# A change to a kernel

A Trainium2 kernel in Tile. Each change is traced through the code before it is run; then its result is given, and at the end why.

## The inputs

From the reference program:

~~~python
kernel_name = 'mk_adaln_ffn_d2_seqx_r8_230b3b'
~~~

The reference program's inputs, by name, type and shape:

~~~text
x: float32 [8, 256, 128]
itok_B_0_2: int32 [8]
itok_B_0_8: int32 [8]
L0_cond_W1: float32 [128, 32]
L0_cond_b1: float32 [32]
L0_cond_v: float32 [32]
L0_ffn_gate_weight: float32 [8, 128]
L0_ffn_w1: float32 [8, 512, 128]
L0_ffn_b1: float32 [8, 512]
L0_ffn_w2: float32 [8, 128, 512]
L0_ffn_b2: float32 [8, 128]
L1_cond_W1: float32 [10, 128, 32]
L1_cond_b1: float32 [10, 32]
L1_cond_W2: float32 [10, 32, 128]
L1_cond_b2: float32 [10, 128]
L1_cond_gamma: float32 [10, 128]
L1_cond_beta: float32 [10, 128]
L1_ffn_gate_w: float32 [128, 8]
L1_ffn_w1: float32 [8, 128, 512]
L1_ffn_b1: float32 [8, 512]
L1_ffn_w2: float32 [8, 512, 128]
L1_ffn_b2: float32 [8, 128]
L1_ffn_gamma: float32 [128]
L1_ffn_beta: float32 [128]
~~~

## The kernel

This version passes the check below. Parts that the changes do not touch are left out, as marked.

~~~python
import itertools
from collections import deque
from contextlib import ExitStack
import concourse.bass as bass
import concourse.tile as tile
from concourse import mybir
from concourse.masks import make_identity
from concourse._compat import with_exitstack
F32 = mybir.dt.float32
I32 = mybir.dt.int32
BF16 = mybir.dt.bfloat16
AF = mybir.ActivationFunctionType
ALU = mybir.AluOpType
AX = mybir.AxisListType
SYNC = mybir.DependencyInfo(mybir.DependencyClass.Sync, mybir.DependencyReason.DATA)
SP, PE, DVE = mybir.EngineType.SP, mybir.EngineType.PE, mybir.EngineType.DVE
ACT, POOL = mybir.EngineType.Activation, mybir.EngineType.Pool
PSUM = bass.MemoryType.PSUM
DRAM = bass.MemoryType.DRAM
B, S, D = 8, 256, 128
P = 128
NT = B * S // P
NG = 4
GT = NT // NG
GN = GT * P
UNITS = [(0, 0, 4), (1, 0, 4), (2, 0, 4), (3, 0, 2), (3, 2, 2)]
NU = len(UNITS)
SLOTS = {2: 17, 3: 21, 4: 39}
E, HC = 8, 4
A = 32
LANE = 64
NL = 10
KTH = 4 * 128 * 6 - 1
NEG = -1.0e30
LN_EPS = 1.0e-5
NSCR = 15
RCAP = NT * P
ROWS = E * RCAP
ROW_BITS = 15
RW = D + 2
NSLOT = SLOTS[NU - 1]
SURE = 36
EARLY = 6
SETTLED = max(SLOTS[NU - 2] + E, 4 * EARLY + E - 1)
NOWHERE = 1 << 20
SEARCH = 16
SEARCH_GAP = 3
CHAIN_GAP = 5
GATES_GAP = 16
DRAIN = 4
LEAD = 5
PRIMED = 3
AHEAD = 2
# ... lines 54 to 60 left out
C_LG = C_B21 + E
C_LB = C_LG + 1
NCOL = C_LB + 1
XW = D + E + 1
def halves(u):
    g, o, nt = UNITS[u]
    b = (g * GT + o) // 2
    return (b, b + 1) if nt == GT else (b, b)
@with_exitstack
def tile_adaln_ffn_d2(ctx: ExitStack, tc: tile.TileContext, x, ptype, lang, cols, b1v,
# ... lines 71 to 73 left out
    const = ctx.enter_context(tc.tile_pool(name="const", bufs=1))
    first = ctx.enter_context(tc.tile_pool(name="first", bufs=E))
    keep = ctx.enter_context(tc.tile_pool(name="keep", bufs=NG))
    work = ctx.enter_context(tc.tile_pool(name="work", bufs=2))
    small = ctx.enter_context(tc.tile_pool(name="small", bufs=4))
    dram = ctx.enter_context(tc.tile_pool(name="dram", bufs=1, space=DRAM))
    psb = ctx.enter_context(tc.tile_pool(name="psb", bufs=4, space=PSUM))
    psy = ctx.enter_context(tc.tile_pool(name="psy", bufs=2, space=PSUM))
    pss = ctx.enter_context(tc.tile_pool(name="pss", bufs=2, space=PSUM))
    xg, xp = [], []
    for g in range(NG):
        xg.append(keep.tile([P, GT, XW], F32, tag="xg", name=f"xg{g}"))
        xp.append(work.tile([P, 2, S], F32, tag="scr", name=f"xp{g}", bufs=NSCR))
    ptb = const.tile([P, B], I32, name="ptb")
    lgi = const.tile([P, B], I32, name="lgi")
    col = const.tile([P, NCOL], F32, name="col")
    bva = const.tile([A, 2], F32, name="bva")
    ident = const.tile([P, P], F32, name="ident")
    beginning = ExitStack()
    beginning.enter_context(tc.manual_schedule(engines={PE, DVE, ACT, POOL}))
    ones = const.tile([P, P], F32, name="ones")
    nc.vector.memset(ones, 1.0)
    make_identity(nc, ident)
    used = const.tile([P, E], F32, name="used")
    nc.vector.memset(used, 0.0)
    nc.gpsimd.dma_start(out=bva, in_=b1v)
    nc.gpsimd.dma_start(out=col, in_=cols)
    nc.gpsimd.dma_start(out=ptb, in_=ptype.partition_broadcast(P))
    for g in range(NG):
        for i, queue in enumerate((nc.sync, nc.scalar)):
            queue.dma_start(out=xp[g][:, i, :], in_=xv[g, i].rearrange("p u d -> p (u d)"))
    nc.sync.dma_start(out=lgi, in_=lang.partition_broadcast(P))
    for g in range(NG):
        for i in range(2):
            nc.sync.dma_start(out=xg[g][:, 2 * i:2 * i + 2, :D], in_=xv[g, i])
    w10s, w20s = [], []
    for e in range(E):
        t = first.tile([P, HC * P], F32, tag="w1", name=f"w10_{e}")
        nc.sync.dma_start(out=t, in_=w10[e])
        w10s.append(t)
        t = first.tile([P, HC, D], F32, tag="w2", name=f"w20_{e}")
        nc.sync.dma_start(out=t, in_=w20[e])
        w20s.append(t)
    for g in range(NG):
        nc.gpsimd.memset(xg[g][:, :, XW - 1:], 1.0)
    of_tile = const.tile([P, 2, 2], F32, name="of_tile")
# ... lines 120 to 123 left out
    hide = work.tile([P, HC, GN], F32, tag="hT", name="hide")[:, :3, :]
    nc.vector.memset(hide, 0.0)
    for i, (sign, keeps) in enumerate(((-1, ALU.is_ge), (1, ALU.is_ge), (1, ALU.not_equal))):
        nc.gpsimd.affine_select(out=hide[:, i, :], in_=hide[:, i, :],
                                pattern=[[sign, 2], [-sign, 2], [-2 * sign, P]], compare_op=keeps, fill=NEG,
                                base=0, channel_multiplier=2 * sign)
    at_home = const.tile([P, B], F32, name="at_home")
    nc.gpsimd.memset(at_home, NEG)
    nc.gpsimd.affine_select(out=at_home, in_=at_home, pattern=[[-A, NG], [-1, 2]], compare_op=ALU.is_equal, fill=0.0,
                            base=0, channel_multiplier=1)
    jrow = const.tile([P, 2], F32, name="jrow")
    nc.gpsimd.iota(jrow, pattern=[[1, 2]], base=0, channel_multiplier=2,
                   allow_small_or_imprecise_dtypes=True)
    ptf = const.tile([P, B], F32, name="ptf")
    nc.gpsimd.tensor_copy(ptf, ptb)
    e0 = const.tile([P, B], F32, name="e0")
    nc.gpsimd.tensor_scalar(e0, ptf, 0.0, None, ALU.is_equal)
    e1 = const.tile([P, B], F32, name="e1")
    nc.gpsimd.tensor_scalar(e1, ptf, 1.0, None, ALU.is_equal)
    kind = const.tile([P, B], I32, name="kind")
    nc.gpsimd.tensor_scalar(ptf, e0, -2.0, 2.0, ALU.mult, ALU.add)
    nc.gpsimd.tensor_tensor(ptf, ptf, e1, ALU.subtract)
    nc.gpsimd.tensor_copy(kind, ptf)
    lws, las, lgs = [], [], []
    langs = [nc.values_load(lgi[0:1, b:b + 1], engines=(SP,), min_val=0, max_val=NL - 1,
                            skip_runtime_bounds_check_because="a language's number") for b in range(B)]
    for u, (g, o, nt) in enumerate(UNITS):
        la = const.tile([LANE + A + 1, D + 1], F32, name=f"lw2_{u}")
        las.append(la)
        for i, b in enumerate(halves(u)):
            if nt == GT or not i:
                t = const.tile([P, A], F32, name=f"lw1_{b}")
                nc.sync.dma_start(out=t, in_=lw1[bass.ds(langs[b] * P, P), :])
                lws.append(t)
            nc.sync.dma_start(out=la[i * LANE:i * LANE + A + 1, :], in_=lw2[bass.ds(langs[b] * (A + 1), A + 1), :])
            if nt == GT or not i:
                t = const.tile([P, 2 * D], F32, name=f"lgb_{b}")
                nc.sync.dma_start(out=t, in_=lgb[bass.ds(langs[b], 1), :].rearrange("o w -> (o w)").partition_broadcast(P))
                lgs.append(t)
    logit = const.tile([P, E, NT], F32, name="logit")
    xT, poolT, resid, gd0 = {}, {}, {}, {}
    done = set()
    def scratch(name):
        return work.tile([P, 2, S], F32, tag="scr", name=name, bufs=NSCR)
    front = work.tile([P, HC, GN], F32, tag="hT", name="front").rearrange("p c n -> p (c n)")
    fwd, bwd, top = (front[:, GN + i * S:GN + (i + 1) * S] for i in range(3))
    nc.gpsimd.memset(fwd[:, 0:1], NEG)
    nc.gpsimd.memset(bwd[:, S - 1:], NEG)
    idle = pss.tile([P, GN], F32, tag="sm", name="idle")
    def pass_time(n, weights, rhs):
        for _ in range(n):
            nc.tensor.matmul(idle[:, :rhs.shape[1]], lhsT=weights, rhs=rhs, start=True, stop=True)
    pass_time(7, ones, ones)
    vw = small.tile([P, 2, A], F32, tag="sl", name="vw", bufs=1)
    nc.vector.memset(vw, 0.0)
    bv = const.tile([P, 2], F32, name="bv")
    def turned_tokens(g):
        tp = psb.tile([P, GT, P], F32, tag="big", name=f"xTp{g}")
        for t in range(GT):
            nc.tensor.transpose(tp[:, t, :], xp[g][:, t // 2, t % 2 * P:(t % 2 + 1) * P], ident)
        xT[g] = keep.tile([P, GN], F32, tag="xT", name=f"xT{g}")
        nc.scalar.copy(xT[g], tp.rearrange("p t d -> p (t d)"))
    units, inner, gps = {}, {}, {}
    def products(g):
        units[g] = psb.tile([P, P], F32, tag="big", name=f"units{g}")
        for t in range(GT):
            nc.tensor.matmul(units[g][t * A:(t + 1) * A, :], lhsT=col[:, C_W1:C_W1 + A],
                             rhs=xT[g][:, t * P:(t + 1) * P], start=True, stop=True)
    def bent(g):
        inner[g] = const.tile([P, P], F32, name=f"inner{g}")
        nc.scalar.activation(inner[g], units[g], AF.Tanh, bias=bv[:, 0:1])
    def gate_logits(g, some=range(GT)):
        if g not in gps:
            space = (psb, "big") if g < 2 else (psy, "y")
            gps[g] = space[0].tile([P, GT, P], F32, tag=space[1], name=f"g0p{g}")
        for t in some:
            nc.tensor.matmul(gps[g][:, t, :], lhsT=xT[g][:, t * P:(t + 1) * P], rhs=col[:, :P], start=True, stop=True)
        if GT - 1 in some and g < 2:
            taken(g)
    def taken(g):
        nc.scalar.copy(xg[g][:, :, D:D + E], gps[g][:, :, C_G0:C_G0 + E])
    sp = pss.tile([P, S], F32, tag="sm", name="scp")
    def scores(groups):
        for u in range(2):
            for g in groups:
                nc.tensor.matmul(sp[g * A:(g + 1) * A, :].rearrange("b (p u) -> b p u", u=2)[:, :, u],
                                 lhsT=vw[:, u, :], rhs=inner[g], start=True, stop=True)
    turned_tokens(0)
    pass_time(1, ones, ones)
    turned_tokens(1)
    bvp = psy.tile([P, 2], F32, tag="y", name="bvp")
    for t in range(GT):
        nc.tensor.matmul(bvp[t * A:(t + 1) * A, :], lhsT=ident[:A, :A], rhs=bva, start=True, stop=True)
    nc.vector.tensor_copy(bv, bvp)
    nc.vector.tensor_scalar(vw[:, :, :2], of_tile, bv[:, 1:2], None, ALU.mult)
    products(0)
    bent(0)
    turned_tokens(2)
    products(1)
    bent(1)
    turned_tokens(3)
    products(2)
    bent(2)
    gate_logits(0, range(2))
    scores(range(2))
    products(3)
    bent(3)
    gate_logits(0, range(2, GT))
    out8 = const.tile([P, 3], F32, name="out8")
    for i, flag in enumerate((e0, e1)):
        own = small.tile([P, B], F32, tag="own", name=f"own{i}", bufs=2)
        nc.vector.tensor_tensor(own, flag, at_home, ALU.mult)
        nc.vector.tensor_reduce(out8[:, i:i + 1], own, AX.X, ALU.add)
    nc.vector.tensor_tensor(out8[:, 2:3], out8[:, 0:1], out8[:, 1:2], ALU.add)
    apart = nc.vector.tensor_scalar(out8[:, 2:3], out8[:, 2:3], -1.0, NEG, ALU.mult, ALU.add)
    cnt = const.tile([P, 2, B], F32, name="cnt")
    for jt in range(2):
        c1 = small.tile([P, 2], F32, tag="c1", name=f"c1_{jt}")
        nc.vector.tensor_scalar(c1[:, 0:1], jrow[:, jt:jt + 1], float(2 - S), None, ALU.add)
        nc.vector.tensor_scalar(c1[:, 1:2], jrow[:, jt:jt + 1], -1.0, 1.0, ALU.mult, ALU.add)
        nc.vector.tensor_scalar(cnt[:, jt, :], e0, c1[:, 0:1], float(S - 1), ALU.mult, ALU.add)
        nc.vector.scalar_tensor_tensor(cnt[:, jt, :], e1, c1[:, 1:2], cnt[:, jt, :], ALU.mult, ALU.add)
    scores(range(2, NG))
    slp = psy.tile([P, NG, 2, 2], F32, tag="y", name="slp")
    for g in range(NG):
        nc.tensor.matmul(slp[:, g], lhsT=inner[g], rhs=vw[:, :, :2],
                         start=True, stop=True)
    sl = const.tile([P, NG, 2, 2], F32, name="sl")
    nc.scalar.copy(sl, slp)
    gate_logits(1)
    pass_time(2, ident, xT[0][:, :S])
    nc.vector.tensor_tensor_scan(fwd[:, 1:], sp[:, :S - 1], out8[:, 1:2].to_broadcast([P, S - 1]), NEG,
                                 ALU.max, ALU.add)
    nc.vector.tensor_tensor_scan(bwd[:, S - 2::-1], sp[:, :0:-1], out8[:, 0:1].to_broadcast([P, S - 1]), NEG,
                                 ALU.max, ALU.add)
    nc.vector.scalar_tensor_tensor(fwd, sp, out8[:, 2:3], fwd, ALU.add, ALU.max)
    nc.vector.tensor_tensor(top.rearrange("b (u p) -> b p u", u=2), fwd.rearrange("b (p u) -> b p u", u=2),
                            bwd.rearrange("b (p u) -> b p u", u=2), ALU.max)
    tops = [psb.tile([P, 2, S], F32, tag="big", name=f"top{g}") for g in range(NG)]
    for i in range(2):
        for g in range(NG):
            quadrant = slice(g * A, (g + 1) * A)
            nc.tensor.matmul(tops[g][:, i, :], lhsT=ident[quadrant, g * A + i:g * A + i + 1].to_broadcast([A, P]),
                             rhs=top[quadrant, :], start=True, stop=True)
    for g in range(2, NG):
        gate_logits(g)
    masks = {}
    def probs(b):
        g, i = b // 2, b % 2
        m = scratch(f"probs{b}")
        table = nc.values_load(kind[0:1, b:b + 1], engines=(DVE,), min_val=0, max_val=2,
                               skip_runtime_bounds_check_because="2 - 2 e0 - e1, of flags")
        nc.vector.tensor_tensor(m, hide[:, bass.ds(table, 1), :].rearrange("p k (t j) -> p (k t) j", t=2),
                                tops[g][:, i, :].unsqueeze(1).to_broadcast([P, 2, S]), ALU.subtract)
        for lt in range(2):
            nc.scalar.activation(m[:, lt, :], m[:, lt, :], AF.Exp, bias=sl[:, g, lt, i:i + 1])
        masks[b] = m
    pooled = {}
    def pool(b, space):
        m, g, i = masks[b], b // 2, b % 2
        pp = space[0].tile([P, 2, XW], F32, tag=space[1], name=f"poolp{b}")
        for jt in range(2):
            for lt in range(2):
                nc.tensor.matmul(pp[:, jt, :], lhsT=m[:, lt, jt * P:(jt + 1) * P], rhs=xg[g][:, 2 * i + lt, :],
                                 start=(lt == 0), stop=(lt == 1))
        pooled[b] = pp
    def scaled(b):
        pp = pooled[b]
        rs = small.tile([P, 2], F32, tag="rs", name=f"rs{b}")
        nc.vector.tensor_tensor(rs, pp[:, :, XW - 1], cnt[:, :, b], ALU.mult)
        nc.vector.reciprocal(rs, rs)
        pooled[b] = scratch(f"pooled{b}")[:, :, :D]
        nc.vector.tensor_tensor(pooled[b], pp[:, :, :D], rs.unsqueeze(2).to_broadcast([P, 2, D]), ALU.mult)
        nc.vector.tensor_tensor(logit.rearrange("p e t -> p t e")[:, 2 * b:2 * b + 2, :], pp[:, :, D:D + E],
                                rs.unsqueeze(2).to_broadcast([P, 2, E]), ALU.mult)
    def turned(g, space):
        tp = space[0].tile([P, GT, P], F32, tag=space[1], name=f"poolTp{g}")
        for t in range(GT):
            nc.tensor.transpose(tp[:, t, :], pooled[2 * g + t // 2][:, t % 2, :], ident)
        poolT[g] = keep.tile([P, GN], F32, tag="poolT", name=f"poolT{g}")
        nc.vector.tensor_copy(poolT[g], tp.rearrange("p t d -> p (t d)"))
        done.add(("pool", g))
    for b in range(B):
        probs(b)
        if b < 2:
            taken(b + 2)
    BIG, Y, SM = (psb, "big"), (psy, "y"), (pss, "sm")
    pool(0, SM)
    pool(1, SM)
    pool(2, Y)
# ... lines 314 to 322 left out
    def poolings():
        pool(7, SM)
        for b in (2, 3, 7):
            scaled(b)
        yield
        yield
        for g in range(1, NG):
            turned(g, SM)
            yield
            yield
    nhalf = const.tile([P, GT], F32, name="nhalf")
    begin = nc.gpsimd.memset(nhalf, -0.5)
    tc.add_manual_dep(begin.ins, apart.ins.name, SYNC, reason="leaves the vector engine its port until then")
    rank = const.tile([P, E], F32, name="rank")
    nc.gpsimd.iota(rank, pattern=[[-1, E]], base=E, channel_multiplier=0,
                   allow_small_or_imprecise_dtypes=True)
    tri = const.tile([P, P], BF16, name="tri")
    nc.gpsimd.memset(tri, 1.0)
    nc.gpsimd.affine_select(out=tri, in_=tri, pattern=[[1, P]], compare_op=ALU.is_gt, fill=0.0,
                            base=0, channel_multiplier=-1)
    one16 = const.tile([P, P], BF16, name="one16")
    nc.gpsimd.memset(one16, 1.0)
    eoff = const.tile([P, E], F32, name="eoff")
    nc.gpsimd.iota(eoff, pattern=[[RCAP, E]], base=0, channel_multiplier=0,
                   allow_small_or_imprecise_dtypes=True)
    dest = const.tile([P, 2, NT], I32, name="dest")
    nc.gpsimd.iota(dest.rearrange("p s (n t) -> p s n t", t=2), pattern=[[1, 2], [4 * P, B], [2, 2]], base=0,
                   channel_multiplier=4)
    full = const.tile([P, NT], F32, name="full")
    nc.gpsimd.iota(full, pattern=[[P, NT]], base=P, channel_multiplier=0,
                   allow_small_or_imprecise_dtypes=True)
    begun = const.tile([P, NT], F32, name="begun")
    nc.gpsimd.iota(begun, pattern=[[P, NT]], base=1, channel_multiplier=0,
                   allow_small_or_imprecise_dtypes=True)
    upto = const.tile([P, E, E], F32, name="upto")
    nc.gpsimd.memset(upto, 1.0)
    nc.gpsimd.affine_select(out=upto, in_=upto, pattern=[[1, E], [-1, E]], compare_op=ALU.is_ge, fill=0.0,
                            base=0, channel_multiplier=0)
    kth = const.tile([P, NSLOT], F32, name="kth")
    nc.gpsimd.iota(kth, pattern=[[1, NSLOT]], base=0, channel_multiplier=0,
                   allow_small_or_imprecise_dtypes=True)
    empty = work.tile([P, GT, RW], F32, tag="zr", name="empty", bufs=4)
    nc.gpsimd.memset(empty, 0.0)
    steps = const.tile([P, SEARCH + 1, 3], I32, name="steps")
    nc.gpsimd.memset(steps, 0)
    half = SEARCH - 2
    nc.gpsimd.tensor_copy(steps[:, half + 1, :], kth[:, 1:4])
    nc.gpsimd.tensor_scalar(steps[:, half, :], kth[:, 1:4], 2.0, None, ALU.mult)
    known = 1
    while known < half + 1:
        n = min(known, half + 1 - known)
        nc.gpsimd.tensor_scalar(steps[:, half + 1 - known - n:half + 1 - known, :], steps[:, half + 1 - n:half + 1, :],
                                float(4 ** known), None, ALU.mult)
        known += n
    nowhere = const.tile([P, GT], F32, name="nowhere")
    nc.gpsimd.memset(nowhere, float(NOWHERE))
    has = [const.tile([LANE + A + 1, S], F32, name=f"ha{i}") for i in range(2)]
    for ha in has:
# ... lines 381 to 383 left out
    b2p = pss.tile([E, P], F32, tag="sm", name="b2p")
    nc.tensor.transpose(b2p, col[:, C_B21:C_B21 + E], ident)
    b2r = const.tile([E, P], F32, name="b2r")
    nc.vector.tensor_copy(b2r, b2p)
    def rows_to_dram(src, n, name):
        tp = pss.tile([P, P], F32, tag="sm", name=f"gTp_{name}")
        nc.tensor.transpose(tp[:n, :], src, ident)
        ts = work.tile([P, P], F32, tag="gT", name=f"gT_{name}")
        nc.vector.tensor_copy(ts[:n, :], tp[:n, :])
        d = dram.tile([n, P], F32, name=f"gd_{name}")
        nc.gpsimd.dma_start(out=d, in_=ts[:n, :])
        return d
    def threshold():
        lflat = logit.rearrange("p e t -> p (e t)")
        def below(values, name):
            n = values.shape[1]
            c = small.tile([P, 3], BF16, tag="kc", name=f"kc_{name}")
            for i in range(n):
                flags = small.tile([P, P], BF16, tag="flags", name=f"fl_{name}_{i}", bufs=2)
                with nc.allow_low_precision("counts up to 128, which bf16 holds exactly"):
                    nc.vector.tensor_scalar(flags, lflat, values[:, i:i + 1], None, ALU.is_lt, ALU.add,
                                            accum_out=c[:, i:i + 1])
            tot = pss.tile([P, 3], F32, tag="sm", name=f"kt_{name}")
            nc.tensor.matmul(tot[:, :n], lhsT=one16, rhs=c[:, :n], start=True, stop=True)
            return tot[:, :n]
        tot = below(steps.bitcast(F32)[:, SEARCH, 0:1], "s")
        found = small.tile([P, 1], I32, tag="found", name="found_s")
        nc.vector.tensor_scalar(found, tot, float(KTH), -1.0, ALU.is_gt, ALU.mult)
        for k, low in enumerate((*range(29, 0, -2), 0)):
            n = 3 if low else 1
            trial = small.tile([P, 3], I32, tag="tr", name=f"tr_{low}")[:, :n]
            nc.vector.tensor_scalar(trial, steps[:, k, :n], found, None, ALU.bitwise_xor)
            for _ in range(SEARCH_GAP if k else 0):
                yield
            tot = below(trial.bitcast(F32), str(low))
            ok = small.tile([P, 3], F32, tag="ok", name=f"ok_{low}")[:, :n]
            up = small.tile([P, 1], F32, tag="up", name=f"up_{low}")
            nc.vector.tensor_scalar(ok, tot, float(KTH), None, ALU.is_le, ALU.add, accum_out=up)
            bits = small.tile([P, 1], I32, tag="bits", name=f"bits_{low}")
            nc.vector.tensor_scalar(bits, up, float(1 << low), None, ALU.mult)
            after = small.tile([P, 1], I32, tag="found", name=f"found_{low}")
            nc.vector.tensor_tensor(after, found, bits, ALU.bitwise_xor)
            found = after
        gate = const.tile([P, P], F32, name="gate")
# ... lines 428 to 431 left out
    def tokens_first(src, nt, name):
        tp = pss.tile([P, GT, P], F32, tag="sm", name=name)
        for t in range(nt):
            nc.tensor.transpose(tp[:, t, :], src[:, t * P:(t + 1) * P], ident)
        return tp[:, :nt, :]
    def normed(src, dst, name):
        nt = src.shape[1]
        mv = small.tile([P, GT, 2], F32, tag="mv", name=f"mv_{name}")
        for t in range(nt):
            st = small.tile([P, 6], F32, tag="st", name=f"st_{name}_{t}")
# ... lines 442 to 445 left out
        ve = small.tile([P, GT], F32, tag="ve", name=f"ve_{name}")[:, :nt]
        nc.vector.tensor_scalar(ve, mv[:, :nt, 1], LN_EPS, None, ALU.add)
        rstd = small.tile([P, GT], F32, tag="rstd", name=f"rstd_{name}")[:, :nt]
        nc.gpsimd.tensor_tensor(rstd, ve, nhalf[:, :nt], ALU.pow)
        yield
        for t in range(nt):
            nc.vector.tensor_scalar(dst[:, t, :], src[:, t, :], mv[:, t, 0:1], rstd[:, t:t + 1],
                                    ALU.subtract, ALU.mult)
            if t == 1:
                yield
    def over_experts(v):
        return v.unsqueeze(2).to_broadcast([P, v.shape[1], E])
    def top_one(v, name):
        nt = v.shape[1]
        mx = small.tile([P, GT], F32, tag="mx", name=f"mx_{name}")[:, :nt]
        nc.vector.tensor_reduce(mx, v, AX.X, ALU.max)
        s = small.tile([P, GT, E], F32, tag="s", name=f"s_{name}")[:, :nt, :]
        nc.vector.tensor_tensor(s, v, over_experts(mx), ALU.is_equal)
        nc.vector.tensor_tensor(s, s, rank.unsqueeze(1).to_broadcast([P, nt, E]), ALU.mult)
        ms = small.tile([P, GT], F32, tag="ms", name=f"ms_{name}")[:, :nt]
        nc.vector.tensor_reduce(ms, s, AX.X, ALU.max)
        oh = small.tile([P, GT, E], F32, tag="oh", name=f"oh_{name}")[:, :nt, :]
        nc.vector.tensor_tensor(oh, s, over_experts(ms), ALU.is_equal)
        return oh, mx
    xs = dram.tile([ROWS + GT * P, RW], F32, name="xs")
    ys = dram.tile([2 * NT * P, D], F32, name="ys")
    last, lists, scatters, tiles = [None], {}, [], []
    holding = const.tile([P, E], F32, name="holding")
    b2d = dram.tile([E, P], F32, name="b2d")
    b2all = const.tile([P, E, D], F32, name="b2all")
    w21 = const.tile([P, E, HC * D], F32, name="w21")
    nc.gpsimd.tensor_copy(empty.bitcast(I32)[:, :, D], nowhere)
    nc.sync.dma_start(out=b2d, in_=b2r)
    for e in range(E):
        nc.sync.dma_start(out=w21[:, e, :], in_=w21d[e].rearrange("p c d -> p (c d)"))
    nc.sync.dma_start(out=b2all.rearrange("p e d -> p (e d)"),
                      in_=b2d.rearrange("e d -> (e d)").partition_broadcast(P))
    rows = xs.rearrange("(p m t) c -> p m (t c)", p=P, t=GT)
    nc.sync.dma_start(out=rows, in_=empty.rearrange("p t c -> p (t c)").unsqueeze(1).to_broadcast(list(rows.shape)))
    def cumulated(f, name):
        shape = [P, 2, E, E]
        c3 = small.tile(shape, F32, tag="c3", name=f"c3_{name}", bufs=1)
        nc.vector.tensor_tensor(c3, upto.unsqueeze(1).to_broadcast(shape), f.unsqueeze(2).to_broadcast(shape), ALU.mult)
        cf = small.tile([P, 2, E], F32, tag="cf", name=f"cf_{name}", bufs=2)
        nc.vector.tensor_reduce(cf, c3, AX.X, ALU.add)
        nc.vector.tensor_scalar(cf[:, 1, :], cf[:, 1, :], cf[:, 0, E - 1:], None, ALU.add)
        return cf
    def tiles_of(counts, edges, name, f=None):
        c2 = small.tile([P, E, NT], F32, tag="c2", name=f"c2_{name}", bufs=1)
        nc.vector.tensor_tensor(c2, counts.unsqueeze(2).to_broadcast([P, E, NT]),
                                edges.unsqueeze(1).to_broadcast([P, E, NT]), ALU.is_ge)
        if f is None:
            f = small.tile([P, E], F32, tag="f", name=f"nf_{name}", bufs=2)
        nc.vector.tensor_reduce(f, c2, AX.X, ALU.add)
        return f
    def listed(f, cf, first, k0, k1, name):
        n = k1 - k0
        shape = [P, n, 2 * E]
        past = small.tile(shape, F32, tag="past", name=f"past_{name}", bufs=1)
        nc.vector.tensor_tensor(past, kth[:, :n].unsqueeze(2).to_broadcast(shape),
                                cf.rearrange("p i e -> p (i e)").unsqueeze(1).to_broadcast(shape), ALU.is_ge)
        ek = small.tile([P, n], F32, tag="ek", name=f"ek_{name}", bufs=1)
        nc.vector.tensor_reduce(ek, past, AX.X, ALU.add)
        nc.vector.scalar_tensor_tensor(ek, past[:, :, E - 1], -float(E), ek, ALU.mult, ALU.add)
        step = small.tile([P, 2 * E], F32, tag="step", name=f"step_{name}", bufs=1)
        fl = first.rearrange("p i e -> p (i e)")
        nc.vector.tensor_tensor(step[:, :2 * E - 1], fl[:, :2 * E - 1], fl[:, 1:], ALU.subtract)
        nc.vector.tensor_copy(step[:, 2 * E - 1:], fl[:, 2 * E - 1:])
        nc.vector.tensor_tensor(step, step, f.rearrange("p i e -> p (i e)"), ALU.add)
        nc.vector.tensor_tensor(past, past, step.unsqueeze(1).to_broadcast(shape), ALU.mult)
        row = small.tile([P, n], F32, tag="row", name=f"row_{name}", bufs=1)
        nc.vector.tensor_reduce(row, past, AX.X, ALU.add)
        nc.vector.tensor_tensor(row, kth[:, :n], row, ALU.subtract)
        nc.vector.tensor_scalar(row, row, fl[:, 0:1], None, ALU.add)
        nc.vector.tensor_scalar(row, row, float(P), None, ALU.mult)
        nc.vector.scalar_tensor_tensor(row, ek, float(RCAP), row, ALU.mult, ALU.add)
        nc.vector.tensor_scalar(row, row, float(ROWS), None, ALU.min)
        nc.vector.tensor_scalar(ek, ek, float(E - 1), None, ALU.min)
        rows = const.tile([P, 2, n], I32, name=f"rows_{name}")
        nc.vector.scalar_tensor_tensor(rows[:, 0, :], ek, float(1 << ROW_BITS), row, ALU.mult, ALU.add)
        nc.vector.tensor_copy(rows[:, 1, :], ek)
        return rows
    def adapt(u, acc):
        g, o, nt = UNITS[u]
        n, t0 = nt * P, g * GT + o
        batches = range(t0 // 2, (t0 + nt) // 2)
        x2T = work.tile([P, GN], F32, tag="x2T", name=f"x2T{u}")[:, :n]
        nc.vector.tensor_tensor(x2T, acc, xT[g][:, o * P:o * P + n], ALU.add)
        yield
        fp = tokens_first(acc, nt, f"fp{u}")
        x2 = work.tile([P, GT, D], F32, tag="x2", name=f"x2_{u}")[:, :nt, :]
# ... lines 537 to 539 left out
        hp = psb.tile([LANE + A, S], F32, tag="big", name=f"adp{u}")[:, :m]
        ha = has[u % 2][:, :m]
        for i, b in enumerate(halves(u)):
            nc.tensor.matmul(hp[lanes[i], :], lhsT=lws[b], rhs=x2T[:, i * m:(i + 1) * m], start=True, stop=True)
        for lane in lanes:
            nc.vector.tensor_scalar(ha[lane, :], hp[lane, :], las[u][lane, D:D + 1], 0.0, ALU.add, ALU.max)
        yield
        yield
        dps = [psb.tile([P, 2, D], F32, tag="big", name=f"dp{u}_{i}") for i in range(2)]
        for t in range(nt // 2):
            for i, lane in enumerate(lanes):
                rows = slice(lane.start, lane.stop + 1)
                nc.tensor.matmul(dps[i][:, t, :], lhsT=ha[rows, t * P:(t + 1) * P], rhs=las[u][rows, :D],
                                 start=True, stop=True)
        z = work.tile([P, GT, D], F32, tag="xr", name=f"xr{u}")[:, :nt, :]
        for i in range(2):
# ... lines 556 to 560 left out
        for i, b in enumerate(batches):
            zb = z[:, 2 * i:2 * i + 2, :]
            nc.vector.tensor_tensor(zb, zb, lgs[b][:, :D].unsqueeze(1).to_broadcast([P, 2, D]), ALU.mult)
            nc.vector.tensor_tensor(zb, zb, lgs[b][:, D:].unsqueeze(1).to_broadcast([P, 2, D]), ALU.add)
            yield
        zr = [work.tile([P, GT, RW], F32, tag="zr", name=f"zr{u}_{s}", bufs=4)[:, :nt, :] for s in range(2)]
        zn = zr[0][:, :, :D]
        yield from normed(z, zn, f"f{u}")
        if nt == GT:
            resid[g] = keep.tile([P, GT, D], F32, tag="xT", name=f"resid{g}")
        elif not o:
            resid[g] = const.tile([P, GT, D], F32, name=f"resid{g}")
# ... lines 573 to 579 left out
        zp = psb.tile([P, GT, P], F32, tag="big", name=f"znp{u}")[:, :nt, :]
        for t in range(nt):
            nc.tensor.transpose(zp[:, t, :], zn[:, t, :], ident)
        if nt == GT:
            zt = keep.tile([P, GN], F32, tag="poolT", name=f"znT{u}")
        else:
            zt = work.tile([P, n], F32, tag="znT", name=f"znT{u}", bufs=1)
        nc.vector.tensor_scalar(zt, zp.rearrange("p t d -> p (t d)"), col[:, C_LG:C_LG + 1],
                                col[:, C_LB:C_LB + 1], ALU.mult, ALU.add)
        yield
        yield
        if nt == GT:
            lq = pss.tile([P, P], F32, tag="sm", name=f"l1q{u}")
            for t in range(nt):
                nc.tensor.matmul(lq[t * A:(t + 1) * A, :], lhsT=col[:, C_G1:C_G1 + A], rhs=zt[:, t * P:(t + 1) * P],
                                 start=True, stop=True)
            ls = work.tile([P, P], F32, tag="gT", name=f"l1s{u}")
            nc.vector.tensor_copy(ls, lq)
            yield
            yield
            lp = pss.tile([P, GT, A], F32, tag="sm", name=f"l1p{u}")
            nc.tensor.transpose(lp.rearrange("p t c -> p (t c)"), ls, ident)
            lp = lp[:, :, :E]
        else:
            lp = pss.tile([P, GT, E], F32, tag="sm", name=f"l1p{u}")[:, :nt, :]
            for t in range(nt):
                nc.tensor.matmul(lp[:, t, :], lhsT=zt[:, t * P:(t + 1) * P], rhs=col[:, C_G1:C_G1 + E],
                                 start=True, stop=True)
        lg = small.tile([P, GT, E], F32, tag="ex", name=f"lg{u}")[:, :nt, :]
        nc.vector.tensor_copy(lg, lp)
        oh1, l1 = top_one(lg, f"p{u}")
        yield
        rest = small.tile([P, GT, E], F32, tag="ex2", name=f"rest{u}")[:, :nt, :]
# ... lines 613 to 615 left out
        th = small.tile([P, GT], F32, tag="den", name=f"th{u}")[:, :nt]
        nc.vector.tensor_tensor(th, l1, l2, ALU.subtract)
        nc.scalar.activation(th, th, AF.Tanh, scale=0.5)
        sel = small.tile([P, GT, E], BF16, tag="sel", name=f"sel{u}")[:, :nt, :]
        nc.vector.tensor_tensor(sel, oh1, oh2, ALU.add)
        sofar = small.tile([P, GT + 1, E], BF16, tag="sofar", name=f"sofar{u}", bufs=2)[:, :nt + 1, :]
# ... lines 622 to 630 left out
        kp = pss.tile([P, GT + 1, E], F32, tag="sm", name=f"kp{u}")[:, :nt + 1, :]
        flat = kp.rearrange("p t e -> p (t e)")
        nc.tensor.matmul(flat, lhsT=one16, rhs=sofar.rearrange("p t e -> p (t e)"), start=True, stop=False)
        nc.tensor.matmul(flat[:, :nt * E], lhsT=tri, rhs=sel.rearrange("p t e -> p (t e)"), start=False, stop=True)
        for s in range(2):
            nc.vector.tensor_scalar(zr[s][:, :, D + 1], th, 0.5 - s, 0.5, ALU.mult, ALU.add)
        yield
        at = small.tile([P, GT, E], F32, tag="at", name=f"at_{u}")[:, :nt, :]
        nc.vector.tensor_tensor(at, kp[:, :nt, :], eoff.unsqueeze(1).to_broadcast([P, nt, E]), ALU.add)
        if u in SLOTS:
            counts = small.tile([P, E], F32, tag="counts", name=f"counts{u}", bufs=2)
            nc.vector.tensor_copy(counts, kp[:, nt, :])
        if t0 < 2 * EARLY <= t0 + nt:
            some = small.tile([P, E], F32, tag="some", name="some", bufs=1)
            nc.vector.tensor_copy(some, kp[:, 2 * EARLY - t0, :])
            tiles_of(some, begun, "some", holding)
        for s, oh in enumerate((oh1, oh2)):
            wh = small.tile([P, GT, E], F32, tag="s", name=f"wh{u}_{s}")[:, :nt, :]
            nc.vector.tensor_tensor(wh, oh, at, ALU.mult)
            pos = small.tile([P, GT], I32, tag="pos", name=f"pos{u}_{s}")[:, :nt]
            with nc.allow_low_precision("whole numbers below 2 ** 24"):
                nc.vector.tensor_reduce(pos, wh, AX.X, ALU.add)
            for t in range(nt):
                move = nc.gpsimd.indirect_dma_start(
                    out=xs, out_offset=bass.IndirectOffsetOnAxis(ap=pos[:, t:t + 1], axis=0),
                    in_=zr[s][:, t, :], in_offset=None)
                tc.declare_no_dep(move.ins, group="scattered", reason="no two tokens share a row")
                tc.add_to_no_dep_group("scattered", move.ins)
                scatters.append((u, move.ins.name))
                tc.add_to_no_dep_group(f"scattered {u}", move.ins)
                for v in range(u):
                    if v in SLOTS:
                        tc.declare_no_dep(move.ins, group=f"loads {v}", reason="full tiles get no more rows")
            yield
        if u in SLOTS:
            k0, k1 = SLOTS.get(u - 1, 0), SLOTS[u]
            f = tiles_of(counts, begun if u == NU - 1 else full, str(u))
            at2, f2, new = (small.tile([P, 2, E], F32, tag=t, name=f"{t}{u}", bufs=1) for t in ("at2", "f2", "new"))
            nc.vector.tensor_copy(at2[:, 0, :], used)
            nc.vector.tensor_tensor(at2[:, 1, :], f, holding, ALU.min)
            nc.vector.tensor_tensor(at2[:, 1, :], at2[:, 1, :], used, ALU.max)
            nc.vector.tensor_tensor(f2[:, 0, :], at2[:, 1, :], used, ALU.subtract)
            nc.vector.tensor_tensor(f2[:, 1, :], f, at2[:, 1, :], ALU.subtract)
            cf = cumulated(f2, str(u))
            lists[u] = listed(f2, cf, at2, k0, k1, str(u))
            if u == NU - 1:
                total = const.tile([P, 1], I32, name="total")
                nc.vector.tensor_copy(total, cf[:, 1, E - 1:])
                tiles.append(total)
            if u < NU - 1:
                nc.vector.tensor_tensor(new, cf, f2, ALU.subtract)
                nc.vector.tensor_scalar(new, new, -1.0, float(k1 - k0), ALU.mult, ALU.add)
                nc.vector.tensor_scalar(new, new, 0.0, None, ALU.max)
                nc.vector.tensor_tensor(new, new, f2, ALU.min)
                for i in range(2):
# ... lines 686 to 688 left out
    def run(key, steps):
        yield from steps
        done.add(key)
    ready = itertools.count(-GATES_GAP)
    gates0 = []
    def pump():
        if gd0:
            n = next(ready)
            if not n:
                gates0.append(gd0[0])
            if waiting and n >= 0 and n % DRAIN == 0:
                waiting.popleft()()
        if behind:
            if next(behind[0], done) is done:
                behind.popleft()
    def finished(key):
        while key not in done:
            pump()
    def layer(name, act, sources, w1s, w2s, cb1, cb2, gates, before, then, early):
        accs, missing = {}, [E] * NU
        def accumulate(u, e, y, bias):
            g, o, nt = UNITS[u]
            n, t0 = nt * P, e * NT + g * GT + o
            gbc = work.tile([P, GN], F32, tag="gbc", name=f"gbc_{name}{u}_{e}", bufs=4)[:, :n]
            nc.sync.dma_start(out=gbc, in_=gates[0][t0:t0 + nt, :].rearrange("t p -> (t p)").partition_broadcast(P))
            begun = u in accs
            if not begun:
                accs[u] = work.tile([P, GN], F32, tag="acc", name=f"acc_{name}{u}", bufs=3)[:, :n]
            part = work.tile([P, GN], F32, tag="part", name=f"part_{name}{u}_{e}")[:, :n] if begun else accs[u]
# ... lines 718 to 726 left out
        def second(u, e, hT):
            nt = UNITS[u][2]
            n = nt * P
            yp = psy.tile([P, GN], F32, tag="y", name=f"yp_{name}{u}_{e}")[:, :n]
# ... lines 731 to 737 left out
            else:
                y = scratch(f"y_{name}{u}_{e}").rearrange("p a b -> p (a b)")[:, :n]
                nc.scalar.activation(y, yp, AF.Identity, bias=b2)
                waiting.append(lambda u=u, e=e, y=y: accumulate(u, e, y, None))
        due = deque()
        for u, (g, o, nt) in enumerate(UNITS):
            n = nt * P
            finished((before, g))
            for e in range(E):
                hT = work.tile([P, HC, GN], F32, tag="hT", name=f"hT_{name}{u}_{e}")[:, :, :n]
                for c in range(HC):
                    hp = psb.tile([P, GN], F32, tag="big", name=f"hp_{name}{u}_{e}_{c}")[:, :n]
# ... lines 750 to 760 left out
    def listing(k):
        return min(u for u in SLOTS if k < SLOTS[u])
    def expert(k, *engines):
        rows, i = lists[listing(k)], k - SLOTS.get(listing(k) - 1, 0)
        return nc.values_load(rows[0:1, 1, i:i + 1], engines=engines, min_val=0, max_val=E - 1,
                              skip_runtime_bounds_check_because="at most E - 1, a sum of flags")
    def fetch(k):
        u = listing(k)
        rows, i = lists[u], k - SLOTS.get(u - 1, 0)
        both = nc.values_load(rows[0:1, 0, i:i + 1], engines=(SP,), min_val=0, max_val=((E - 1) << ROW_BITS) + ROWS,
                              skip_runtime_bounds_check_because="at most E - 1, and at most ROWS")
        at = (both & ((1 << ROW_BITS) - 1)).with_bounds(min_val=0, max_val=ROWS)
        ek = (both >> ROW_BITS).with_bounds(min_val=0, max_val=E - 1)
        xt = work.tile([P, RW], F32, tag="xt", name=f"xt{k}", bufs=LEAD + 2 * AHEAD + 2)
        move = nc.sync.dma_start(out=xt, in_=xs[bass.ds(at, P), :])
        for v, name in scatters if k in (0, *SLOTS.values()) else ():
            if v <= u:
                tc.add_manual_dep(move.ins, name, SYNC, reason="rows of full tiles")
# ... lines 779 to 781 left out
        wt = first.tile([P, HC * P], F32, tag="w1", name=f"wt{k}")
# ... lines 783 to 785 left out
    def turn(k, xt, wt):
        tp = pss.tile([P, P], F32, tag="sm", name=f"xtp{k}")
        nc.tensor.transpose(tp, xt[:, :D], ident)
        xc = work.tile([P, P], F32, tag="xc", name=f"xc{k}", bufs=AHEAD + 3)
        nc.vector.tensor_scalar(xc, tp, col[:, C_LG:C_LG + 1], col[:, C_LB:C_LB + 1], ALU.mult, ALU.add)
        b1 = small.tile([P, HC], F32, tag="b1", name=f"b1_{k}", bufs=AHEAD + 3)
        nc.vector.tensor_copy(b1, b1all[:, bass.ds(expert(k, DVE), 1), :].rearrange("p o c -> p (o c)"))
        return k, xt, wt, xc, b1
    def hidden(k, xt, wt, xc, b1):
        hp = psb.tile([P, HC, P], F32, tag="big", name=f"hps{k}")
        hT = work.tile([P, HC, P], F32, tag="scr", name=f"hs{k}", bufs=NSCR)
        b2 = work.tile([P, GN], F32, tag="gbc", name=f"b2_{k}", bufs=4)[:, :D]
        nc.vector.tensor_tensor(b2, b2all[:, bass.ds(expert(k, DVE), 1), :].rearrange("p o d -> p (o d)"),
                                xt[:, D + 1:D + 2].to_broadcast([P, D]), ALU.mult)
        for c in range(HC):
            nc.tensor.matmul(hp[:, c, :], lhsT=wt[:, c * P:(c + 1) * P], rhs=xc, start=True, stop=True)
        for c in range(HC):
            nc.scalar.activation(hT[:, c, :], hp[:, c, :], AF.Gelu, bias=b1[:, c:c + 1])
        return k, xt, hT, b2
    def output(k, xt, hT, b2):
        ek = expert(k, PE)
        yp = psy.tile([P, D], F32, tag="y", name=f"yps{k}")
# ... lines 808 to 810 left out
        yt = first.tile([P, HC, D], F32, tag="w2", name=f"yt{k}")[:, 0, :]
# ... lines 812 to 815 left out
        tc.declare_no_dep(move.ins, group="outputs", reason="no two outputs share a row")
# ... lines 817 to 825 left out
    def load(n, part, queue, group=None):
        y = work.tile([P, 2, 2 * D], F32, tag="scr", name=f"yg{n}_{part.start}", bufs=NSCR)[:, part, :]
        move = queue.dma_start(out=y, in_=yv[n, :, part, :])
        if group:
            tc.add_to_no_dep_group(group, move.ins)
        loaded.append((n, part, y))
    def add():
        n, part, y = loaded.popleft()
        o = resid[n // 2][:, n % 2 * 2 + part.start:n % 2 * 2 + part.stop, :]
        tc.keep_in_program_order(nc.vector.tensor_tensor(o, y[:, :, :D], o, ALU.add))
        tc.keep_in_program_order(nc.vector.tensor_tensor(o, o, y[:, :, D:], ALU.add))
        return n, part, o
    def store(queue, n, part, o):
        tc.keep_in_program_order(queue.dma_start(out=of[n][:, part, :], in_=o))
    fetched, flipped, hid = deque(), deque(), deque()
    def proceed(ahead, between=lambda: None):
        if len(flipped) > ahead:
            hid.append(hidden(*flipped.popleft()))
        between()
        if len(hid) > ahead:
            output(*hid.popleft())
    def ahead(k):
        if k < SURE:
            finished(("first", listing(k)))
            fetched.append(fetch(k))
    def early():
        for k in range(LEAD + PRIMED):
            ahead(k)
        for _ in range(PRIMED):
            flipped.append(turn(*fetched.popleft()))
# ... lines 856 to 898 left out
def kernel(**inputs):
# ... lines 900 to 904 left out
    i = {k: _np.asarray(v) for k, v in inputs.items()}
    def rows(a):
        return a.reshape(E, HC, P).transpose(2, 0, 1).reshape(P, E * HC)
    cols = _np.concatenate([
# ... lines 909 to 930 left out
    ins, args = {}, []
    for name, a in arrays.items():
        a = _np.ascontiguousarray(a)
        ins[f"in_{name}_dram"] = a
        args.append(nc.dram_tensor(f"in_{name}_dram", a.shape, _mybir.dt.from_np(a.dtype), kind="ExternalInput").ap())
    args.append(nc.dram_tensor("out_0_dram", (B, S, D), F32, kind="ExternalOutput").ap())
# ... lines 937 to 941 left out
~~~

## The check

Each version is built for the chip and then run in the instruction-level simulator with its race detector on. The run must end, and the outputs must be finite and agree with the reference within bounds. A version can fail by a data race, a semaphore race, a deadlock, NaN or inf, wrong values, a read of memory that it has not written, or a refusal by the build. The simulator fills memory that was never written with NaN and refuses most reads of bytes that still belong to an earlier tile. Tile gives a tile its slot at its first write; tiles of one tag take their slots in the order in which the code first writes them, while other ready work may be reordered; a deadlock over slots is found when the kernel is built.

## Change 1, to the kernel above

~~~diff
--- before.py
+++ after.py
@@ -97,11 +97,11 @@
     used = const.tile([P, E], F32, name="used")
     nc.vector.memset(used, 0.0)
     nc.gpsimd.dma_start(out=bva, in_=b1v)
-    nc.gpsimd.dma_start(out=col, in_=cols)
     nc.gpsimd.dma_start(out=ptb, in_=ptype.partition_broadcast(P))
     for g in range(NG):
         for i, queue in enumerate((nc.sync, nc.scalar)):
             queue.dma_start(out=xp[g][:, i, :], in_=xv[g, i].rearrange("p u d -> p (u d)"))
+    nc.sync.dma_start(out=col, in_=cols)
     nc.sync.dma_start(out=lgi, in_=lang.partition_broadcast(P))
     for g in range(NG):
         for i in range(2):
@@ -173,7 +173,7 @@
     def pass_time(n, weights, rhs):
         for _ in range(n):
             nc.tensor.matmul(idle[:, :rhs.shape[1]], lhsT=weights, rhs=rhs, start=True, stop=True)
-    pass_time(7, ones, ones)
+    pass_time(5, ones, ones)
     vw = small.tile([P, 2, A], F32, tag="sl", name="vw", bufs=1)
     nc.vector.memset(vw, 0.0)
     bv = const.tile([P, 2], F32, name="bv")
@@ -209,26 +209,21 @@
                 nc.tensor.matmul(sp[g * A:(g + 1) * A, :].rearrange("b (p u) -> b p u", u=2)[:, :, u],
                                  lhsT=vw[:, u, :], rhs=inner[g], start=True, stop=True)
     turned_tokens(0)
-    pass_time(1, ones, ones)
     turned_tokens(1)
     bvp = psy.tile([P, 2], F32, tag="y", name="bvp")
     for t in range(GT):
         nc.tensor.matmul(bvp[t * A:(t + 1) * A, :], lhsT=ident[:A, :A], rhs=bva, start=True, stop=True)
     nc.vector.tensor_copy(bv, bvp)
     nc.vector.tensor_scalar(vw[:, :, :2], of_tile, bv[:, 1:2], None, ALU.mult)
+    turned_tokens(2)
     products(0)
     bent(0)
-    turned_tokens(2)
-    products(1)
-    bent(1)
     turned_tokens(3)
-    products(2)
-    bent(2)
-    gate_logits(0, range(2))
+    for g in range(1, NG):
+        products(g)
+        bent(g)
     scores(range(2))
-    products(3)
-    bent(3)
-    gate_logits(0, range(2, GT))
+    scores(range(2, NG))
     out8 = const.tile([P, 3], F32, name="out8")
     for i, flag in enumerate((e0, e1)):
         own = small.tile([P, B], F32, tag="own", name=f"own{i}", bufs=2)
@@ -236,22 +231,14 @@
         nc.vector.tensor_reduce(out8[:, i:i + 1], own, AX.X, ALU.add)
     nc.vector.tensor_tensor(out8[:, 2:3], out8[:, 0:1], out8[:, 1:2], ALU.add)
     apart = nc.vector.tensor_scalar(out8[:, 2:3], out8[:, 2:3], -1.0, NEG, ALU.mult, ALU.add)
-    cnt = const.tile([P, 2, B], F32, name="cnt")
-    for jt in range(2):
-        c1 = small.tile([P, 2], F32, tag="c1", name=f"c1_{jt}")
-        nc.vector.tensor_scalar(c1[:, 0:1], jrow[:, jt:jt + 1], float(2 - S), None, ALU.add)
-        nc.vector.tensor_scalar(c1[:, 1:2], jrow[:, jt:jt + 1], -1.0, 1.0, ALU.mult, ALU.add)
-        nc.vector.tensor_scalar(cnt[:, jt, :], e0, c1[:, 0:1], float(S - 1), ALU.mult, ALU.add)
-        nc.vector.scalar_tensor_tensor(cnt[:, jt, :], e1, c1[:, 1:2], cnt[:, jt, :], ALU.mult, ALU.add)
-    scores(range(2, NG))
     slp = psy.tile([P, NG, 2, 2], F32, tag="y", name="slp")
     for g in range(NG):
         nc.tensor.matmul(slp[:, g], lhsT=inner[g], rhs=vw[:, :, :2],
                          start=True, stop=True)
     sl = const.tile([P, NG, 2, 2], F32, name="sl")
     nc.scalar.copy(sl, slp)
+    gate_logits(0)
     gate_logits(1)
-    pass_time(2, ident, xT[0][:, :S])
     nc.vector.tensor_tensor_scan(fwd[:, 1:], sp[:, :S - 1], out8[:, 1:2].to_broadcast([P, S - 1]), NEG,
                                  ALU.max, ALU.add)
     nc.vector.tensor_tensor_scan(bwd[:, S - 2::-1], sp[:, :0:-1], out8[:, 0:1].to_broadcast([P, S - 1]), NEG,
@@ -259,11 +246,14 @@
     nc.vector.scalar_tensor_tensor(fwd, sp, out8[:, 2:3], fwd, ALU.add, ALU.max)
     nc.vector.tensor_tensor(top.rearrange("b (u p) -> b p u", u=2), fwd.rearrange("b (p u) -> b p u", u=2),
                             bwd.rearrange("b (p u) -> b p u", u=2), ALU.max)
-    tops = [psb.tile([P, 2, S], F32, tag="big", name=f"top{g}") for g in range(NG)]
+    tops = [psb.tile([P, S], F32, tag="big", name="top0"), pss.tile([P, S], F32, tag="sm", name="top1")]
+    for g in range(1, NG):
+        pair = psb.tile([P, 2, S], F32, tag="big", name=f"tops{g}")
+        tops += [pair[:, 0, :], pair[:, 1, :]]
     for i in range(2):
         for g in range(NG):
             quadrant = slice(g * A, (g + 1) * A)
-            nc.tensor.matmul(tops[g][:, i, :], lhsT=ident[quadrant, g * A + i:g * A + i + 1].to_broadcast([A, P]),
+            nc.tensor.matmul(tops[2 * g + i], lhsT=ident[quadrant, g * A + i:g * A + i + 1].to_broadcast([A, P]),
                              rhs=top[quadrant, :], start=True, stop=True)
     for g in range(2, NG):
         gate_logits(g)
@@ -274,7 +264,7 @@
         table = nc.values_load(kind[0:1, b:b + 1], engines=(DVE,), min_val=0, max_val=2,
                                skip_runtime_bounds_check_because="2 - 2 e0 - e1, of flags")
         nc.vector.tensor_tensor(m, hide[:, bass.ds(table, 1), :].rearrange("p k (t j) -> p (k t) j", t=2),
-                                tops[g][:, i, :].unsqueeze(1).to_broadcast([P, 2, S]), ALU.subtract)
+                                tops[b].unsqueeze(1).to_broadcast([P, 2, S]), ALU.subtract)
         for lt in range(2):
             nc.scalar.activation(m[:, lt, :], m[:, lt, :], AF.Exp, bias=sl[:, g, lt, i:i + 1])
         masks[b] = m
@@ -303,10 +293,17 @@
         poolT[g] = keep.tile([P, GN], F32, tag="poolT", name=f"poolT{g}")
         nc.vector.tensor_copy(poolT[g], tp.rearrange("p t d -> p (t d)"))
         done.add(("pool", g))
+    cnt = const.tile([P, 2, B], F32, name="cnt")
     for b in range(B):
         probs(b)
         if b < 2:
             taken(b + 2)
+    for jt in range(2):
+        c1 = small.tile([P, 2], F32, tag="c1", name=f"c1_{jt}")
+        nc.vector.tensor_scalar(c1[:, 0:1], jrow[:, jt:jt + 1], float(2 - S), None, ALU.add)
+        nc.vector.tensor_scalar(c1[:, 1:2], jrow[:, jt:jt + 1], -1.0, 1.0, ALU.mult, ALU.add)
+        nc.vector.tensor_scalar(cnt[:, jt, :], e0, c1[:, 0:1], float(S - 1), ALU.mult, ALU.add)
+        nc.vector.scalar_tensor_tensor(cnt[:, jt, :], e1, c1[:, 1:2], cnt[:, jt, :], ALU.mult, ALU.add)
     BIG, Y, SM = (psb, "big"), (psy, "y"), (pss, "sm")
     pool(0, SM)
     pool(1, SM)
~~~

### Trace

1. The hunks, in order.
- H1: the `col` load leaves the GpSimd queue and is issued on `nc.sync`, after the `xp` loads and before `lgi`.
- H2: `pass_time(7, ...)` becomes 5; touches `idle` (pss, "sm").
- H3: `pass_time(1, ...)` removed; `turned_tokens(2)` moves ahead of `products(0)`; products/bent 1..3 become a loop; `gate_logits(0, ...)` leaves; `scores(range(2, NG))` moves up. Tag "big", `sp`.
- H4: the `cnt` block leaves; `gate_logits(0)` goes before `gate_logits(1)`; `pass_time(2, ...)` removed.
- H5: `tops` becomes eight [P, S] views, indexed `2 * g + i`: `top0` ("big"), `top1` ("sm"), and halves of `tops1..3` ("big").
- H6: `probs` reads `tops[b]`.
- H7: `cnt` is declared before the `probs` loop and filled after it.

2. H1. `col` is an F32 tile, and a cast during DMA is the one feature that would tie this load to GpSimd. The dtype of `cols` is set in `kernel`, whose deciding lines are left out; nothing is guessed there. The printed use is a plain copy. Its first reader is `products(0)` (`lhsT=col[:, C_W1:C_W1 + A]`), later in the code, so Tile gives that matmul a wait on the DMA. The SP instructions ahead of it are four `xp` loads with no wait on compute, so the new position adds no cycle.

3. H2 and removed fillers. `idle` is written only, with `start=True, stop=True`. Its last access is now the fifth matmul of `pass_time(5, ...)`, before `turned_tokens(0)`. Its "sm" slot is released earlier than before. The removed matmuls read `ones`, `ident` and `xT[0]` and produced nothing that is consumed, so no wait of use disappears.

4. H3, tag "big" (4 slots), first writes in code order: xTp0, xTp1, xTp2, units0, xTp3, units1, units2, units3, g0p0, g0p1, top0, tops1, tops2, tops3.
- xTp0, xTp1, xTp2, units0 fill the four slots.
- xTp3 needs xTp0 released: `nc.scalar.copy(xT[0], ...)`, which precedes it and waits only on the xTp0 transposes.
- units1 needs the copy to `xT[1]`, units2 the copy to `xT[2]`, units3 `bent(0)`.
- ACT order: copy0, copy1, copy2, bent0, copy3, bent1, bent2, bent3. `bent(0)` needs `bv`, written by `tensor_copy(bv, bvp)` before `turned_tokens(2)`. `products(3)` reads `xT[3]`, written by `turned_tokens(3)` above the loop.
- g0p0 and g0p1 take slots released by copy3 and bent1.
Every release is an instruction earlier in the code than the write that needs it; the chain has no cycle.

5. `scores`. Both calls follow `bent(3)`, so `inner[0..3]` exist. `vw` is zeroed by `memset` and then filled in `[:, :, :2]` before them. For g = 0..3 the output is partitions 0, 32, 64, 96 of `sp`, u = 0 and 1, every matmul its own group. All 128 x 256 elements are written before the first scan reads `sp[:, :S - 1]`.

6. H4. `gate_logits(0)` uses `some=range(GT)`, writes `gps[0][:, 0..3, :]`, and `GT - 1 in some and g < 2` calls `taken(0)` once. Its reader `pool(0, SM)` comes far later. The tile is [128, 4, 128] fp32, 2048 B, one bank.

7. Tag "big" at `tops`. The four slots hold units2, units3, g0p0, g0p1, released by bent2, bent3, taken0, taken1, all on ACT before any `probs` activation. top0, tops1, tops2, tops3 then take exactly four slots, as top0..top3 did. Sizes: `top0` 1024 B, each pair 2048 B, within one bank.

8. Tag "sm" (2 slots): idle, `scp`, now `top1`, then poolp0, poolp1. Does `top1` find a slot? `idle` is released (step 3), so `top1` takes it at i = 1, g = 0. `sp` is released by `scalar_tensor_tensor(fwd, sp, ...)`, so poolp0 takes that one. poolp1 needs `top1` released: its single reader is the DVE `tensor_tensor` in `probs(1)`, which precedes `pool(1, SM)` in the code and depends on no pooling matmul. After that the two slots hold poolp0 and poolp1, the same state as before; what follows in lines 314 to 322 is left out and unchanged.

9. Indices. Old: batch b = 2g + i reads `tops[g][:, i, :]`. New list: 0 top0, 1 top1, 2/3 halves of tops1, 4/5 tops2, 6/7 tops3. Writer `tops[2 * g + i]`, reader `tops[b]`: b = 0 is (0,0), b = 5 is (2,1), b = 7 is (3,1). They agree. `tops[b].unsqueeze(1).to_broadcast([P, 2, S])` starts from shape [128, 256] for a whole tile and for a half alike. Whole tiles are already operands in this kernel: `rank.unsqueeze(1)` and `transpose(tp, xt[:, :D], ident)`. The DVE instruction has one PSUM input, `hide` being SBUF.

10. Row tiles and banks. These matmuls have K = 32, with `ident` and `top` starting at partition 32g, so g selects the row tile. The Trainium skill, "PSUM — Partial Sum Buffer", states that two TensorE writes from different row tiles into one bank can collide. PE sequence: top0 (row 0), tops1 (1), tops2 (2), tops3 (3), top1 (0), tops1, tops2, tops3. All are live tiles in separate banks, and each pair receives both halves from one row tile g. Slot predecessors: `top1` follows `idle`, whose matmuls lie far earlier and are ordered by the slot release. The next PE writes, `gate_logits(2)` and `(3)`, go to "y". The next writer of the `top1` bank is poolp1, behind the DVE read. No bank receives two row tiles unordered.

11. PE write against DVE read. `probs(0)` may read `top0` once its one matmul completes; no other write goes to that bank. `probs(2)` reads half 0 of `tops1`, whose half 1 is written earlier in the code; Tile serializes same-bank accesses of two engines within one tensor. The second `start=True` in a pair clears bits only, as that page states, and nothing accumulates there, so half 0 keeps its data.

12. Tag "y" (2 slots): bvp, slp, g0p2, g0p3, poolp2. bvp is released by the `bv` copy, slp by `nc.scalar.copy(sl, slp)`; g0p2 and g0p3 by `taken(2)`, `taken(3)` in the `probs` loop. The order is untouched.

13. H7. Outside its own fill, `cnt` is read only in `scaled(b)`, `cnt[:, :, b]`. The first printed calls of `pool` and `scaled` come after the new fill, and jt = 0, 1 cover both rows. Inputs `jrow`, `e0`, `e1` are const tiles written by GpSimd at the start. `c1` needs 2 of 4 slots. DVE neighbours: `probs(7)` before, `scaled` after. With the engines held in code order, the eight fill instructions wait on nothing from PE, so they cannot block. `apart` still exists for `add_manual_dep`.

14. Weighing. No fault follows from the printed lines. The riskiest new access is `top1` in "sm": its slot exists because `pass_time(2, ...)` is gone and `idle` dies early, and it is returned by the read of `tops[b]` in `probs(1)` before `pool(1, SM)`. Residual risks, in rank: a slot cycle through the unprinted lines 314 to 322, then a dtype refusal on the `col` load. The forecast is a pass.

Verdict before the run: it passes the check (chance of passing: 88 in 100).

### Result

The version passed the check.

## Why change 1 passed

A near version failed with a data race:

~~~text
PsumBankConflict: PSUM bank conflict (core 0): DVE READ(top0_378) and the earlier PE WRITE(top0_378) both use PSUM bank 2, partitions 0-31, and nothing orders them: the earlier instruction is PE instruction #66 and engine DVE is only synchronized with PE instructions through #62.
Prior Instruction I-386 :  PE Matmult out=[dt.float32@top0_378_set+256:[[512, 128], [1, 256]]] in=[dt.float32@front_262_set+1024:[[2048, 32], [1, 256]], dt.float32@ident_93_set+1:[[128, 32], [0, 128]]] start_tensor_calc=True stop_tensor_calc=True tile_size=(32, 128) tile_position=(0, 0)  update:S[PE_49]+=4
[cut]
~~~

From that version to this one:

~~~diff
--- before.py
+++ after.py
@@ -247,12 +247,13 @@
     nc.vector.tensor_tensor(top.rearrange("b (u p) -> b p u", u=2), fwd.rearrange("b (p u) -> b p u", u=2),
                             bwd.rearrange("b (p u) -> b p u", u=2), ALU.max)
-    tops = [psb.tile([P, 2, S], F32, tag="big", name=f"top{g}") for g in range(NG)]
+    tops = [psb.tile([P, S], F32, tag="big", name="top0"), pss.tile([P, S], F32, tag="sm", name="top1")]
+    for g in range(1, NG):
+        pair = psb.tile([P, 2, S], F32, tag="big", name=f"tops{g}")
+        tops += [pair[:, 0, :], pair[:, 1, :]]
     for i in range(2):
         for g in range(NG):
             quadrant = slice(g * A, (g + 1) * A)
-            row = nc.tensor.matmul(tops[g][:, i, :], lhsT=ident[quadrant, g * A + i:g * A + i + 1].to_broadcast([A, P]),
-                                   rhs=top[quadrant, :], start=True, stop=True)
-            if i:
-                tc.add_to_no_dep_group("second rows", row.ins)
+            nc.tensor.matmul(tops[2 * g + i], lhsT=ident[quadrant, g * A + i:g * A + i + 1].to_broadcast([A, P]),
+                             rhs=top[quadrant, :], start=True, stop=True)
     for g in range(2, NG):
         gate_logits(g)
@@ -263,8 +264,6 @@
         table = nc.values_load(kind[0:1, b:b + 1], engines=(DVE,), min_val=0, max_val=2,
                                skip_runtime_bounds_check_because="2 - 2 e0 - e1, of flags")
-        less = nc.vector.tensor_tensor(m, hide[:, bass.ds(table, 1), :].rearrange("p k (t j) -> p (k t) j", t=2),
-                                       tops[g][:, i, :].unsqueeze(1).to_broadcast([P, 2, S]), ALU.subtract)
-        if not i:
-            tc.declare_no_dep(less.ins, group="second rows", reason="reads its group's first row")
+        nc.vector.tensor_tensor(m, hide[:, bass.ds(table, 1), :].rearrange("p k (t j) -> p (k t) j", t=2),
+                                tops[b].unsqueeze(1).to_broadcast([P, 2, S]), ALU.subtract)
         for lt in range(2):
             nc.scalar.activation(m[:, lt, :], m[:, lt, :], AF.Exp, bias=sl[:, g, lt, i:i + 1])
~~~

The weakest place was the PSUM bank under `tops`. In the near version each `top{g}` is [128, 2, 256] fp32, 2048 B, one bank holding both rows. `tc.add_to_no_dep_group("second rows", row.ins)` and `tc.declare_no_dep(less.ins, group="second rows", ...)` removed the wait of the first-row read on the second-row matmul.

The message names that pair: `I-386` writes `top0_378_set+256`, which is `tops[0][:, 1, :]`, as PE instruction #66. DVE is synchronized only through #62, four matmuls earlier, which fits the write of `tops[0][:, 0, :]`; the reader is the subtraction in `probs(0)`, since the only other DVE reader of `top0`, the one in `probs(1)`, carries no declaration and reads the bytes that #66 writes.

The rule is in the Trainium skill, "PSUM — Partial Sum Buffer": two engines on the same bank and quadrant collide even at disjoint columns. The message agrees.

The passing version drops both declarations and gives batches 0 and 1 their own tiles: `psb.tile([P, S], ..., name="top0")` and `pss.tile([P, S], ..., name="top1")`. Each bank gets one matmul, and its reader waits on it. `tops1` to `tops3` still hold two rows per bank; with no declaration, Tile orders the read of `tops[2]` after the write of `tops[3]`. The same ordering protected `top0` in the kernel before the change. `top1` finds a free "sm" slot: the last printed write of `idle` is in `pass_time(5, ones, ones)`, and the last read of `sp` comes before `top`, the operand of that matmul, is written. No chip run is shown.

The trace in hindsight. One reason in the trace is false, though its conclusion holds. Step 14 says that the slot of `top1` exists because `pass_time(2, ...)` is gone; those matmuls stood ahead of the `tops` matmuls, and `sp` is last read before `top` is written, so a slot was free either way. For the same reason, nothing printed shows that `top1` takes the slot of `idle` rather than that of `sp`, as steps 8 and 10 assume. Step 10 credits the slot release with ordering the `top1` matmul after those of `idle`; the wait of that matmul on `top`, which derives from the later `scores` matmuls, separates them as well. Step 11 decided it: `top0` receives one matmul, and the pairs stay under Tile's same-bank ordering, which is exactly what the near version switched off. Step 8 closed the slot of `top1`; step 14 ranked that slot as the riskiest access, while the near version's message points at the bank of step 11. Step 2 rested on left-out lines of `kernel`, step 8 on the left-out lines after `pool(2, Y)`, and step 13 on unprinted calls of `scaled`. The pass settles these: the `col` load on `nc.sync` builds, no slot cycle exists, and `cnt` is filled before use.

To carry over. When two matmul outputs share one PSUM tile of a single bank, in one quadrant, and another engine reads the first, check that the read and the second write are ordered too, or that each output has its own tile. A `declare_no_dep` between accesses of two engines that is justified by disjoint columns does not hold within one bank and quadrant.
